# A change to a kernel

A Trainium2 kernel in raw Bass. Each change is traced through the code before it is run; then its result is given, and at the end why.

## The inputs

The reference program's inputs, by name, type and shape:

~~~text
x: float32 [3125, 64]
src: int32 [53125]
dst: int32 [53125]
edge_attr_64: float32 [53125, 64]
edge_weight: float32 [53125]
node_vec1: float32 [3125, 1]
node_vec1_n2: float32 [3125, 1]
L1_gnn_qTrans: float32 [64, 64]
L1_gnn_kTrans: float32 [64, 64]
L1_gnn_vTrans: float32 [64, 64]
L2_gnn_W_self: float32 [64, 64]
L2_gnn_b_self: float32 [64]
L2_gnn_W_neigh: float32 [64, 64]
L2_gnn_b_neigh: float32 [64]
L3_gnn_ps_w: float32 [1, 64]
~~~

## The kernel

This version passes the check below. Parts that the changes do not touch are left out, as marked.

~~~python
import concourse.bass as bass
from concourse import mybir
from contextlib import ExitStack
F32, F16, BF16, I32 = mybir.dt.float32, mybir.dt.float16, mybir.dt.bfloat16, mybir.dt.int32
SIZE = {F32: 4, I32: 4, F16: 2, BF16: 2}
ALU, ACT, AX = mybir.AluOpType, mybir.ActivationFunctionType, mybir.AxisListType
N, E, D = 3125, 53125, 64
P = 125
T = N // P
J = E // P
HEADS, HD = 4, D // 4
M1 = D + HEADS
TB = 7
NBANK = -(-T // TB)
K0, ALPHA, EPS = 10, 0.1, 1e-5
CJ = 25
ROUND = 12582912.0
L = 128
C = T + 1
Q = T * C
QT = -(-Q // L)
GSCALE = 4096.0
CH = 4
NCH = -(-T // CH)
JT = J // T
JP = JT + 1
BT = 5
W2 = 2 * C
JH = 9
TA = 14
AG = [4] * 6 + [2]
KG = [14, 12]
SU = 5
OW = L
CP = C // 2
def graph_net(nc, x, src, dst, edge_attr, edge_weight, cj, ci,
              wq, wk, wv, w_self, b_self, w_neigh, b_neigh, ps_w, out):
    ctx = ExitStack()
    with ctx:
        def sb(name, shape, dt=F32):
            return ctx.enter_context(nc.sbuf_tensor(name, shape, dt))
        def sem(name):
            return ctx.enter_context(nc.semaphore(name))
        g_table = nc.dram_tensor("g_table", [N, D], F32).ap()
        kv_table = nc.dram_tensor("kv_table", [N, 2 * D], F32).ap()
        slot_rows = nc.dram_tensor("slot_rows", [3, Q * L], BF16).ap()
        w_table = nc.dram_tensor("w_table", [L * Q, 2], F32).ap()
        edge_place = nc.dram_tensor("edge_place", [E, 3], F32).ap()
        xs = sb("xs", [P, T, D])
        h_room = sb("h_room", [L, C * M1])
        h = h_room[0:P, 0:T * D].rearrange("p (t f) -> p t f", t=T)
        base_room = sb("base_room", [L, C * D])
        base = base_room[0:P, 0:T * D].rearrange("p (t f) -> p t f", t=T)
        hl_room = sb("hl_room", [L, 2 * KG[0] * OW])
        part_room = sb("part_room", [L, 2 * Q])
        part = part_room[:, 0:2 * CH * P].rearrange("p (a n) -> p a n", a=2)
        sl_h = sb("sl_h", [L, Q], F16)
        dl_h = sb("dl_h", [L, Q], F16)
        sls_h = sb("sls_h", [L, Q], F16)
        slot_i = sb("slot_i", [P, J], I32)
        wpa = sb("wpa", [P, J, 2])
# ... lines 62 to 68 left out
        coef = sb("coef", [P, T])
        cjs = sb("cjs", [P, T])
        cis = sb("cis", [P, T])
        wqkv = sb("wqkv", [D, 3 * D])
        w2raw = sb("w2raw", [D, 2 * D])
        w2 = sb("w2", [2 * D, D])
        bias2 = sb("bias2", [1, 2 * D])
        psw = sb("psw", [P, D])
        ident = sb("ident", [L, L])
        ones = sb("ones", [L, L])
        pair = sb("pair", [L, D])
        ones_b = sb("ones_b", [L, 1], BF16)
        lane_i = sb("lane_i", [L, 1], I32)
        lane = sb("lane", [L, 1])
        iota_h = sb("iota_h", [L, Q], F16)
        rep2 = sb("rep2", [L, OW, 2], F16)
        flag = sb("flag", [1, 1], I32)
        top = sb("top", [L, 3])
        top_r = sb("top_r", [L, 3])
        top_g = sb("top_g", [3, 4])
        top_cj = sb("top_cj", [L, 1])
        s_idx = sb("s_idx", [P, 2, SU], I32)
        s_val = sb("s_val", [P, 2, SU, 2])
        arena = sb("arena", [L, -(-T * N // 2)])
        class Carver:
            def __init__(self, at=0):
                self.at = at
            def __call__(self, shape, dt=F32):
                n = 1
                for d in shape[1:]:
                    n *= d
                words = -(-n * SIZE[dt] // 4)
                v = arena[0:shape[0], self.at:self.at + words]
                self.at += words
                assert self.at <= -(-T * N // 2)
                if dt != F32:
                    v = v.bitcast(dt)
                v = v[:, 0:n]
                if len(shape) == 3:
                    v = v.rearrange("p (a b) -> p a b", a=shape[1])
                if len(shape) == 4:
                    v = v.rearrange("p (a b c) -> p a b c", a=shape[1], b=shape[2])
                return v
        adj = arena[0:P, :].bitcast(F16)[:, 0:T * N].rearrange("p (s d) -> p s d", s=T)
        hl = hl_room[:, 0:2 * T * D].bitcast(F16).rearrange("p (a t f) -> p a t f", a=2, t=T)
        rowbc = hl_room[0:P, 0:C * L].bitcast(BF16).rearrange("p (e n) -> p e n", e=2)
        rowT = part_room[:, 0:3 * QT * L // 2].bitcast(BF16).rearrange("p (e c r) -> p e c r", e=3, c=QT)
        wsl = part_room[:, :].rearrange("p (q c) -> p q c", c=2)
        adj_oh = [[hl_room[:, (2 * g + e) * KG[0] * OW // 2:(2 * g + e) * KG[0] * OW // 2 + n * OW // 2].bitcast(BF16)
                   .rearrange("p (a r b) -> p a r b", a=n // 2, b=2) for e in range(2)] for g, n in enumerate(KG)]
        ea_in = hl_room[0:P, 0:2 * CJ * D].rearrange("p (b j f) -> p b j f", b=2, j=CJ)
        cv = Carver()
        src_i, dst_i = cv([P, J], I32), cv([P, J], I32)
        src_f, dst_f = cv([P, J]), cv([P, J])
        st, dt_ = cv([P, J]), cv([P, J])
        s_l, d_l = cv([P, J]), cv([P, J])
        same, last_run = cv([P, J], F16), cv([P, J], F16)
        hits = cv([P, T, J], F16)
        runs = cv([P, T, J], F16)
        picked = cv([P, T, J], F16)
        rank, over, tmp_j = cv([P, J]), cv([P, J]), cv([P, J])
        place = cv([P, J, 3])
        edge_i, first_t = cv([P, J], I32), cv([P, J])
        placed = cv([BT * JT, T // BT, P * 3])
        lane_c, col_c = cv([P, T, JP], F16), cv([P, T, JP], F16)
        load_i = cv([P, J], I32)
        load_c = cv([P, T, JP], BF16)
        rep_s = cv([P, L, JP], F16)
        iota_i = cv([L, Q], I32)
        edge_w = cv([P, J])
# ... lines 139 to 150 left out
        cv = Carver()
        agg = cv([P, NBANK * TB, M1])
        node_end = cv.at
        kvs = cv([P, T, 3 * D])
        hT = cv([D, T, P])
        cv = Carver(node_end)
        cat = cv([P, T, 2 * D])
        catT = cv([2 * D, T, P])
        cv = Carver(node_end + T * 3 * D + T * P)
# ... lines 160 to 165 left out
        idx_s, idx_d = cv([P, 1], I32), cv([P, 1], I32)
        rows, rows_q = cv([P, 2 * D]), cv([P, D])
        qk, att, att2, msg = cv([P, D]), cv([P, HEADS]), cv([P, HEADS]), cv([P, M1])
        zeros = cv([P, 512])
        cv = Carver(arena.shape[1] - T * 3 * M1 - T * 3 * D - 8)
        edge_end = cv.at
        sums = cv([P, T, 3 * M1])
        parts = cv([P, T, 2, 3 * D], F16)
        cv = Carver()
        G1 = cv([L, 2, C, 3 * D])
        G1m = [cv([L, C, M1]), h_room[:, :].rearrange("p (c f) -> p c f", c=C)]
        logit = cv([L, C, HEADS])
        msg1 = cv([L, 2, C, 3 * M1], BF16)
        prod = base_room[:, :].rearrange("p (c f) -> p c f", c=C)
        ohT = cv([P, 2, 2, C * L], BF16)
        ohd_words = cv([L, 2, CP * OW * 2], BF16)
        ohd = [ohd_words[:, g].rearrange("p (a r b) -> p a r b", a=CP, b=2) for g in range(2)]
        assert cv.at <= edge_end
        cv = Carver()
        msgf = cv([L, 2, C, D])
        msg2 = cv([L, 2, C, 2 * D], F16)
        assert cv.at <= 2 * C * 3 * D
        def pairs(lanes, n):
            return lanes.rearrange("p (a b) -> p a b", b=2).unsqueeze(2).to_broadcast([L, n // 2, OW, 2])
        def nodes(n):
            return rep2[:, :, :].unsqueeze(1).to_broadcast([L, n // 2, OW, 2])
        ps = ctx.enter_context(nc.psum_tensor("ps", [L, 8, 512], F32))
        acc = ps[:, 2:2 + NBANK, :]
        class Sems(dict):
            def __missing__(self, name):
                self[name] = sem(name)
                return self[name]
        S = Sems()
        block = ctx.enter_context(nc.Block())
        PASSES = ["deg"] + ["l0"] * K0 + ["l1", "l2", "l3"]
        WIDTH = {"deg": 1, "l0": D, "l1": M1, "l2": D, "l3": D}
        GROUPS = {"l1": [2] * (C // 2), "l2": [7, 6, 6, 7], "l3": [7, 6, 6, 7]}
        RING = 6
        BANKS = [0, 1, 6, 7]
        PLAN = [(stage, owners[(a // per) % len(owners)], a, min(per, n - a))
                for stage, n, per, owners in (("l1_h", T, 4, "va"), ("l1_qkv", T, 2, "va"), ("l2_cat", T, 4, "va"),
                                              ("l2_w", 1, 1, "v"), ("l2_out", T, 8, "v"))
                for a in range(0, n, per)]
        def turn(g):
            return sum(p[1] == PLAN[g][1] for p in PLAN[:g + 1])
        def fill(stage, emit):
            for g, (name, owner, first, n) in enumerate(PLAN):
                if name == stage:
                    if g >= len(BANKS):
                        nc.tensor.wait_ge(S["taken_" + PLAN[g - len(BANKS)][1]], turn(g - len(BANKS)))
                    for k in range(n):
                        last = emit(first + k, k, n, BANKS[g % len(BANKS)])
                    last.then_inc(S["bank_full"], 1)
        def take(eng, me, stage, copy):
            for g, (name, owner, first, n) in enumerate(PLAN):
                if name == stage and owner == me:
                    eng.wait_ge(S["bank_full"], g + 1)
                    copy(first, n, BANKS[g % len(BANKS)]).then_inc(S["taken_" + me], 1)
        def all_taken(eng, stage):
            for g, (name, owner, first, n) in enumerate(PLAN):
                if name == stage and not any(p[0:2] == (stage, owner) for p in PLAN[g + 1:]):
                    eng.wait_ge(S["taken_" + owner], turn(g))
        def path(eng):
            eng.wait_ge(S["flag_ready"], 1)
            return eng.value_load(flag[0:1, 0:1], min_val=0, max_val=1)
        LAST = 4
        ROOMS = {"l1": 1, "l2": 2, "l3": 2}
# ... lines 233 to 276 left out
                def body(d, par, on):
                    if 0 in on:
                        for e, tab in enumerate(tables):
                            room = e if p == "l1" else par
                            sp.wait_ge(S["l1_first" if p == "l1" and e == 0 else p + "_ohT"], d + 1)
                            sp.dma_start(rowbc[:, room], slot_rows[tab, bass.ds(d * (C * L), C * L)].partition_broadcast(P)
                                         ).then_inc(S[p + f"_row{room}"], 16)
# ... lines 284 to 328 left out
        def _(pool):
# ... lines 330 to 332 left out
            pool.memset(ones[:, :], 1.0).then_inc(S["pool_step"], 1)
            pool.memset(ones_b[:, :], 1.0).then_inc(S["pool_step"], 1)
            pool.memset(zero_c, 0.0).then_inc(S["pool_step"], 1)
            pool.memset(earlier, 1.0).then_inc(S["pool_step"], 1)
# ... lines 337 to 351 left out
            for c in range(J // CJ):
                chunk = ea_in[:, c % 2]
                pool.wait_ge(S[f"ea_in{c % 2}"], 16 * (c // 2 + 1))
                pool.tensor_tensor(chunk, chunk, psw[:, :].unsqueeze(1).to_broadcast([P, CJ, D]), ALU.mult).then_inc(S["ea_mult"], 1)
                pool.wait_ge(S["ea_mult"], c + 1)
                w = D // 2
# ... lines 358 to 364 left out
            def gathers(n, p):
                k = 2 if p == "l1" else 1
                pool.wait_ge(S["table_in"], 16 * (n if p == "l0" else n + 1))
                with pool.Fori(0, J) as j:
                    pool.wait_ge(S["idx_ready"], n * J + 1 + j)
                    pool.sem_inc(S["gather_turn"], 1)
                    if p == "l1":
                        pool.indirect_dma_start(rows, None, kv_table, bass.IndirectOffsetOnAxis(idx_s, 0)).then_inc(S[f"gathered{n}"], 16)
                        pool.indirect_dma_start(rows_q, None, g_table, bass.IndirectOffsetOnAxis(idx_d, 0)).then_inc(S[f"gathered{n}"], 16)
                    else:
                        pool.indirect_dma_start(rows[:, 0:D], None, g_table, bass.IndirectOffsetOnAxis(idx_s, 0)).then_inc(S[f"gathered{n}"], 16)
            with pool.If(way < 1):
                pool.wait_ge(S["pa_ready"], 1)
                pool.wait_ge(S["w_cleared"], 16)
                def place_weights(g, half, used):
                    if used is not None:
                        pool.wait_ge(S[f"w_out{half}"], used * (16 * SU))
                        pool.sem_inc(S["place_turn"], 1)
                    at = 0 if used is None else used
                    pool.tensor_copy(s_idx[:, half], slot_i[:, bass.ds(g * SU, SU)]).then_inc(S[f"w_copied{half}"], 1)
                    pool.tensor_copy(s_val[:, half], wpa[:, bass.ds(g * SU, SU), :]).then_inc(S[f"w_copied{half}"], 1)
                    pool.wait_ge(S[f"w_copied{half}"], at * 2 + 2)
                    pool.sem_inc(S["place_turn"], 1)
                    for u in range(SU):
                        pool.indirect_dma_start(w_table, bass.IndirectOffsetOnAxis(s_idx[:, half, u:u + 1], 0), s_val[:, half, u], None
                                                ).then_inc(S[f"w_out{half}"], 16)
                place_weights(0, 0, None)
                place_weights(1, 1, None)
# ... lines 393 to 399 left out
                def layer1(s, par, on):
                    if 3 in on:
                        pool.wait_ge(S["l1_mid"], s - 2)
                        m, o = G1m[1 - par], msg1[:, 1 - par]
                        pool.tensor_tensor(o[:, :, 2 * M1:], m, o[:, :, M1:2 * M1], ALU.subtract).then_inc(S["l1_low"], 1)
                    if 2 in on:
                        pool.wait_ge(S["l1_high"], s - 1)
                        m, o = G1m[par], msg1[:, par]
                        pool.tensor_tensor(m, m, o[:, :, 0:M1], ALU.subtract).then_inc(S["l1_left"], 1)
# ... lines 409 to 411 left out
                    def layer23(s, par, on):
                        if 2 in on:
                            pool.wait_ge(S[p + "_high"], s - 1)
                            pool.tensor_tensor(msg2[:, par, :, D:], msgf[:, par], msg2[:, par, :, 0:D], ALU.subtract
                                               ).then_inc(S[p + "_low"], 1)
# ... lines 417 to 428 left out
        def _(act):
            def std_of_var(n):
                act.wait_ge(S["var_ready"], n)
                act.activation(std[:, :], var[:, :], ACT.Sqrt).then_inc(S["std_ready"], 1)
            def edge_layer(p):
# ... lines 434 to 441 left out
                def body(s, par, on):
                    def rows(a, b):
                        for m in range(a, b):
                            act.wait_ge(S["l1_gath"], (s - 1) * ng + (2 * ng + m + 1))
                            if m == 0:
                                act.wait_ge(S["l1_val"], s)
                            act.activation(G1[:, 1 - par, 2 * m:2 * m + 2, :],
                                           ps[:, m % RING, 0:2 * 3 * D].rearrange("p (c f) -> p c f", c=2),
                                           ACT.Copy).then_inc(S["l1_rows"], 1)
                    if p == "l1":
                        if 1 in on:
                            rows(0, RING)
                        if 3 in on:
                            act.wait_ge(S["l1_left"], s - 2)
                            act.activation(msg1[:, 1 - par, :, M1:2 * M1], G1m[1 - par], ACT.Copy).then_inc(S["l1_mid"], 1)
                        if 2 in on:
                            act.wait_ge(S["l1_logit"], s - 1)
                            act.wait_ge(S["l1_low"], s - 1)
                            act.activation(G1m[par][:, :, D:M1], logit, ACT.Exp).then_inc(S["l1_exp"], 1)
                        if 1 in on:
                            rows(RING, ng)
                        if 2 in on:
                            act.wait_ge(S["l1_val"], s + 1)
                            act.wait_ge(S["l1_scat"], s - 1)
                            act.activation(msg1[:, par, :, 0:M1], G1m[par], ACT.Copy).then_inc(S["l1_high"], 1)
                    elif 2 in on:
                        act.wait_ge(S[p + "_low"], s - 1)
                        act.wait_ge(S[p + "_gath"], (s - 2) * ng + 3 * ng)
                        for k in range(groups[-1]):
                            c = C - groups[-1] + k
                            last = act.activation(msgf[:, par, c, :], ps[:, ng - 1, k * D:(k + 1) * D], ACT.Copy,
                                                  scale=wsl[:, bass.ds((s - 2) * C + c, 1), 0 if p == "l2" else 1])
                        last.then_inc(S[p + "_last_rows"], 1)
                        act.wait_ge(S[p + "_last_rows"], s)
                        act.wait_ge(S[p + "_rows"], (s - 1) * (ng - 1) + (ng - 1))
                        act.wait_ge(S[p + "_scat"], s - 1)
                        act.activation(msg2[:, par, :, 0:D], msgf[:, par], ACT.Copy).then_inc(S[p + "_high"], 1)
                    if 4 in on:
                        act.wait_ge(S[p + "_scat"], s - 1)
                        act.activation(sums[:, bass.ds(s - 4, 1), 0:m1], ps[0:P, RING + par, 0:m1].unsqueeze(1),
                                       ACT.Copy).then_inc(S[p + "_sums"], 1)
                tile_steps(act, body)
            way = path(act)
            with act.If(way < 1):
                act.dma_start(edge_place.rearrange("(p j) c -> p (j c)", p=P), place.rearrange("p j c -> p (j c)")
                              ).then_inc(S["place_out"], 16)
                act.activation(rep_s, iota_h[0:P, 0:L].unsqueeze(2).to_broadcast([P, L, JP]), ACT.Copy).then_inc(S["rep_ready"], 1)
                act.wait_ge(S["place_out"], 16)
                act.dma_start(placed, edge_place.rearrange("(b r p) c -> r b (p c)", r=BT * JT, p=P)).then_inc(S["place_back"], 16)
            std_of_var(1)
            with act.If(way < 1):
                act.wait_ge(S["ln0_done"], 1)
                act.activation(rep2[:, :, :], iota_h[:, 0:OW].unsqueeze(2).to_broadcast([L, OW, 2]), ACT.Copy).then_inc(S["rep_ready"], 1)
                for e in range(3):
                    for hlf in range(2):
                        act.wait_ge(S["rowT_ps"], 2 * e + hlf + 1)
                        n = min(4, QT - 4 * hlf)
                        for c in range(4 * hlf, 4 * hlf + n):
                            k = min(L, Q - c * L)
                            last = act.activation(rowT[0:k, e, c, :], ps[0:k, 2 + 2 * e + hlf, (c % 4) * L:(c % 4 + 1) * L], ACT.Copy)
                        last.then_inc(S["rowT_ready"], 1)
                act.wait_ge(S["ea_used"], J // CJ)
                act.activation(wpa[:, :, 1], wpa[:, :, 1], ACT.Sigmoid).then_inc(S["pa_ready"], 1)
                act.sem_inc(S["adj_taken"], 6)
                with act.Fori(0, T) as d:
                    for g in range(6):
                        act.wait_ge(S["adj_mm"], d * 7 + (g + 8))
                        act.activation(adj[:, 4 * g:4 * g + 4, bass.ds(d * P, P)],
                                       ps[0:P, g, 0:4 * P].rearrange("p (s d) -> p s d", s=4), ACT.Copy).then_inc(S["adj_taken"], 1)
            std_of_var(2)
            with act.If(way < 1):
                act.wait_ge(S["g_ready"], 1)
                act.activation(base, h, ACT.Copy, scale=ALPHA).then_inc(S["base_ready"], 1)
                act.sem_inc(S["mains_taken"], NCH)
                def chunks(i):
                    for u in range(2):
                        for c in range(NCH):
                            n = u * NCH + c
                            act.wait_ge(S["mains"], i * (2 * NCH) + (n + 1))
                            act.wait_ge(S["combined"], i * (2 * NCH) + (n + 1))
                            w = min(CH, T - CH * c) * P
                            act.activation(part[:, n % 2, 0:w], ps[:, c, 0:w], ACT.Copy).then_inc(S["mains_taken"], 1)
                act.wait_ge(S["rows_out"], 96)
                with act.Fori(0, K0 // 2) as i:
# ... lines 526 to 545 left out
            with act.If(way < 1):
                act.wait_ge(S["scaled"], 2)
                act.activation(parts[:, :, 0, 0:D], h, ACT.Copy, scale=GSCALE).then_inc(S["high_ready"], 1)
                edge_layer("l2")
            act.wait_ge(S["l2_done"], 1)
            act.activation(cat[:, :, 0:D], h, ACT.Copy).then_inc(S["cat_norm"], 1)
            take(act, "a", "l2_cat", lambda t, n, b: act.activation(
                catT[:, t:t + n, :], ps[:, b, 0:n * P].rearrange("p (t n) -> p t n", t=n), ACT.Copy))
            std_of_var(5)
            with act.If(way < 1):
                act.wait_ge(S["scaled"], 3)
                act.activation(parts[:, :, 0, 0:D], h, ACT.Copy, scale=top_r[0:P, 0:1]).then_inc(S["high_ready"], 1)
                edge_layer("l3")
        @block.vector
        def _(vec):
            steps = [0]
            def step(ins):
                steps[0] += 1
                ins.then_inc(S["vec_step"], 1)
                vec.wait_ge(S["vec_step"], steps[0])
            class Chain:
                def __init__(self, name):
                    self.name, self.n = name, 0
                def __call__(self, ins, at=None):
                    self.n += 1
                    ins.then_inc(S[self.name], 1)
                    vec.wait_ge(S[self.name], self.n if at is None else at + self.n)
            def per_node(v):
                return v[:, :].unsqueeze(2).to_broadcast([P, T, D])
            n_norms = [0]
            def std_from_act():
                n_norms[0] += 1
                vec.wait_ge(S["std_ready"], n_norms[0])
            def layer_norm(weight=None):
                step(vec.tensor_reduce(mean[:, :], xs[:, :, :], AX.X, ALU.add))
                step(vec.tensor_scalar(mean[:, :], mean[:, :], 1.0 / D, None, ALU.mult))
                step(vec.tensor_tensor(h[:, :, :], xs[:, :, :], per_node(mean), ALU.subtract))
                step(vec.tensor_tensor(base[:, :, :], h[:, :, :], h[:, :, :], ALU.mult))
                step(vec.tensor_reduce(var[:, :], base[:, :, :], AX.X, ALU.add))
                vec.tensor_scalar(var[:, :], var[:, :], 1.0 / D, EPS, ALU.mult, ALU.add).then_inc(S["var_ready"], 1)
                std_from_act()
                step(vec.reciprocal(rstd[:, :], std[:, :]))
                if weight is not None:
                    step(vec.tensor_tensor(rstd[:, :], rstd[:, :], weight[:, :], ALU.mult))
                step(vec.scalar_tensor_tensor(h[:, :, :], h[:, :, :], 0.0, per_node(rstd), ALU.max, ALU.mult))
            taken, chained = [0], [0]
            def gather_aggregate(p):
# ... lines 593 to 595 left out
                with vec.Fori(0, J) as j:
                    vec.wait_ge(S["scattered"], b + j + 1)
                    here, there, here_f = (g_src, g_dst, g_srcf) if p == "l1" else (g_dst, g_src, g_dstf)
                    vec.tensor_copy(idx_d, here[:, bass.ds(j, 1)])
                    vec.tensor_copy(idx_s, there[:, bass.ds(j, 1)]).then_inc(S["idx_ready"], 1)
                    vec.tensor_scalar(hit, node_f, here_f[:, bass.ds(j, 1)], None, ALU.is_equal).then_inc(S["hit_ready"], 1)
                    if p == "deg":
                        vec.memset(msg[:, 0:1], 1.0).then_inc(S["msg_ready"], 1)
# ... lines 604 to 607 left out
                    if p == "l2":
                        vec.tensor_scalar(msg[:, 0:D], rows[:, 0:D], g_w[:, bass.ds(j, 1)], None, ALU.mult).then_inc(S["msg_ready"], 1)
                    if p == "l3":
                        vec.tensor_scalar(msg[:, 0:D], rows[:, 0:D], g_pa[:, bass.ds(j, 1)], None, ALU.mult).then_inc(S["msg_ready"], 1)
                    if p == "l1":
                        vec.tensor_tensor(qk, rows[:, 0:D], rows_q, ALU.mult).then_inc(S["qk_step"], 1)
# ... lines 614 to 618 left out
                        vec.tensor_tensor(msg[:, 0:D].rearrange("p (a d) -> p a d", a=HEADS),
                                          rows[:, D:].rearrange("p (a d) -> p a d", a=HEADS),
                                          msg[:, D:M1].unsqueeze(2).to_broadcast([P, HEADS, HD]), ALU.mult).then_inc(S["msg_ready"], 1)
                taken[0] += 1
                vec.wait_ge(S["scattered"], taken[0] * J + 1)
# ... lines 624 to 628 left out
            def low_part(done, x_ap, scale, a, chain):
                vec.wait_ge(S["high_ready"], done)
                chain(vec.scalar_tensor_tensor(parts[:, :, 1, a:a + D], x_ap, scale, parts[:, :, 0, a:a + D], ALU.mult, ALU.subtract))
            tops = [0]
            def spread_top(n, k, dest, chain):
                tops[0] += 1
                vec.sem_inc(S["top_go"], 1)
                vec.wait_ge(S["top_T"], tops[0])
                chain(vec.tensor_reduce(top_g[0:k, 3:4], ps[0:k, 0, 0:n], AX.X, ALU.max))
                chain(vec.tensor_scalar(top_g[0:k, 3:4], top_g[0:k, 3:4], 1e-30, None, ALU.max))
                vec.tensor_scalar(top_g[0:k, 0:k], ident[0:k, 0:k], top_g[0:k, 3:4], None, ALU.mult).then_inc(S["top_d"], 1)
                vec.wait_ge(S["top_all"], tops[0])
                chain(vec.tensor_copy(dest, ps[:, 1, 0:k]))
            def edge_layer(p, chain):
                ng = len(GROUPS[p])
                ends = 2 if p == "l1" else 1
                lanes = sls_h if p == "l1" else dl_h
                if p == "l1":
                    vec.sem_inc(S["l1_val"], 2)
                else:
                    vec.sem_inc(S[p + "_rows"], ng - 1)
                def ohT_of(s, par, e):
                    if e == 0:
                        vec.wait_ge(S[p + "_gath"], s * ng + ng)
                    if p == "l1":
                        vec.wait_ge(S[f"l1_row{e}"], s * 16 + 16)
                    else:
                        vec.wait_ge(S[p + f"_row{par}"], s * 8 + (16 - 8 * par))
                    done = vec.tensor_scalar(ohT[:, par, e], rowbc[:, e if p == "l1" else par], lane[0:P, :], None, ALU.is_equal)
                    done.then_inc(S[p + "_ohT" if e == ends - 1 else "l1_first"], 1)
                def ohd_of(s, par):
                    vec.wait_ge(S[p + "_scat"], s - 1)
                    vec.tensor_tensor(ohd[par], nodes(C), pairs(lanes[:, bass.ds((s - 2) * C, C)], C),
                                      ALU.is_equal).then_inc(S[p + "_ohd"], 1)
                def layer1(s, par, on):
                    if 2 in on:
                        vec.wait_ge(S["l1_rows"], (s - 1) * ng + ng)
                        vec.tensor_tensor(prod, G1[:, par, :, 0:D], G1[:, par, :, 2 * D:], ALU.mult).then_inc(S["l1_step"], 1)
                    if 0 in on:
                        ohT_of(s, par, 0)
                    if 2 in on:
                        vec.wait_ge(S["l1_step"], (s - 2) * 3 + 1)
                        vec.tensor_reduce(logit.rearrange("p c a -> p (c a)"),
                                          prod.rearrange("p c (a d) -> p (c a) d", a=HEADS), AX.X, ALU.add).then_inc(S["l1_step"], 1)
                    if 0 in on:
                        ohT_of(s, par, 1)
                    if 2 in on:
                        vec.wait_ge(S["l1_step"], (s - 2) * 3 + 2)
                        vec.tensor_scalar(logit, logit, top_r[:, 0:1], -10.0, ALU.mult, ALU.max).then_inc(S["l1_step"], 1)
                        vec.wait_ge(S["l1_step"], (s - 2) * 3 + 3)
                        vec.tensor_scalar(logit, logit, 10.0, None, ALU.min).then_inc(S["l1_logit"], 1)
                        vec.wait_ge(S["l1_exp"], s - 1)
                        vec.tensor_tensor(G1m[par][:, :, 0:D].rearrange("p c (a d) -> p c a d", a=HEADS),
                                          G1[:, par, :, D:2 * D].rearrange("p c (a d) -> p c a d", a=HEADS),
                                          G1m[par][:, :, D:M1].unsqueeze(3).to_broadcast([L, C, HEADS, HD]), ALU.mult
                                          ).then_inc(S["l1_val"], 1)
                        ohd_of(s, par)
                def layer23(s, par, on):
                    if 2 in on:
                        vec.wait_ge(S[p + "_low"], s - 1)
                        c = 0
                        for m, n in enumerate(GROUPS[p][:-1]):
                            vec.wait_ge(S[p + "_gath"], (s - 2) * ng + (2 * ng + m + 1))
                            w = wsl[:, bass.ds((s - 2) * C + c, n), 0 if p == "l2" else 1]
                            vec.tensor_tensor(msgf[:, par, c:c + n, :], ps[:, m, 0:n * D].rearrange("p (c f) -> p c f", c=n),
                                              w.unsqueeze(2).to_broadcast([L, n, D]), ALU.mult).then_inc(S[p + "_rows"], 1)
                            c += n
                    if 0 in on:
# ... lines 697 to 785 left out
            with vec.If(way < 1):
# ... lines 787 to 791 left out
                def column(c):
                    return ps[0:P, c, 0:J].rearrange("p (t k) -> p t k", k=JT)
# ... lines 794 to 796 left out
                fast(vec.tensor_copy(load_c[:, :, 0:JT], load_i.bitcast(F32).rearrange("p (t k) -> p t k", k=JT)))
                vec.wait_ge(S["rep_ready"], 1)
                def sort_tile(t, par):
                    def over(tab, n):
                        return tab[:, bass.ds(t, 1), :].to_broadcast([P, n, JP])
                    vec.wait_ge(S["to_slot"], t + 1)
                    vec.tensor_tensor(hit_col, rep_s[:, 0:W2, :], over(col_c, W2), ALU.is_equal).then_inc(S["hit_col"], 1)
                    vec.wait_ge(S["sorted"], t + 1)
                    vec.tensor_tensor(to_lane[:, par], rep_s, over(lane_c, L), ALU.is_equal).then_inc(S["to_lane"], 1)
                    vec.wait_ge(S["hit_col"], t + 1)
                    vec.tensor_tensor(to_col[:, par], hit_col, over(load_c, W2), ALU.mult).then_inc(S["to_slot"], 1)
# ... lines 808 to 820 left out
                fast(vec.tensor_copy(dl, bits_b))
                fast(vec.tensor_scalar(sl, sl, -1.0, None, ALU.add))
                fast(vec.tensor_scalar(bits, sl, -1.0, None, ALU.is_equal))
                fast(vec.tensor_tensor(dl, dl, bits, ALU.subtract))
                vec.tensor_copy(sl_h[:, :], sl)
                vec.tensor_copy(dl_h[:, :], dl)
                for tab, tab_s in ((sl, sl_s), (dl, dl_s)):
                    by_tile = tab[:, :].rearrange("p (d c) -> p c d", c=C)
                    vec.tensor_copy(tab_s[:, :, 0:T], by_tile[:, 0:T, :])
                    fast(vec.tensor_copy(tab_s[:, :, T], by_tile[:, T, :]))
                fast(vec.tensor_copy(sls_h[:, :].rearrange("p (s c) -> p s c", c=C), sl_s))
                vec.sem_inc(S["slots_ready"], 1)
                def one_hots(d, half):
                    c, n = sum(KG[:half]), KG[half]
                    for e, lanes in enumerate((sl_h, dl_h)):
                        vec.tensor_tensor(adj_oh[half][e], nodes(n), pairs(lanes[:, bass.ds(d * C + c, n)], n),
                                          ALU.is_equal).then_inc(S["adj_oh"], 1)
                def finish(d, used):
                    vec.wait_ge(S["adj_mm"], used)
                    vec.tensor_copy(adj[:, T - 1, bass.ds(d * P, P)], ps[0:P, 6, 0:P]).then_inc(S["adj_last"], 1)
                    vec.tensor_copy(deg[:, bass.ds(d, 1)], ps[0:P, 7, 0:1])
                    vec.wait_ge(S["adj_last"], d + 1)
                    vec.wait_ge(S["adj_taken"], d * 6 + 12)
                    here = adj[:, bass.ds(d, 1), bass.ds(d * P, P)].rearrange("p s d -> p (s d)")
                    vec.tensor_tensor(here, here, ps[0:P, 6, P:2 * P], ALU.add).then_inc(S["adj_done"], 1)
                vec.wait_ge(S["rep_ready"], 2)
                vec.wait_ge(S["ea_used"], J // CJ)
                one_hots(0, 0)
                one_hots(0, 1)
                with vec.Fori(0, T - 1) as i:
                    vec.wait_ge(S["adj_used"], i + 1)
                    one_hots(i + 1, 0)
                    finish(i, i * 7 + 14)
                    one_hots(i + 1, 1)
                finish(T - 1, (T - 1) * 7 + 14)
                vec.wait_ge(S["adj_done"], T + 1)
                fast(vec.tensor_scalar(deg[:, :], deg[:, :], 1.0, None, ALU.max))
            with vec.Else():
                gen = Chain("gen_step")
                vec.sem_inc(S["g_src_free"], 1)
                vec.sem_inc(S["scattered"], 1)
# ... lines 862 to 866 left out
                for c in range(J // CJ):
                    vec.wait_ge(S[f"g_ea_in{c % 2}"], 16 * (c // 2 + 1))
                    ea_c = ea[:, c % 2].rearrange("p (j f) -> p j f", j=CJ)
                    gen(vec.tensor_tensor(ea_c, ea_c, psw[:, :].unsqueeze(1).to_broadcast([P, CJ, D]), ALU.mult))
                    vec.tensor_reduce(g_z[:, c * CJ:(c + 1) * CJ], ea_c, AX.X, ALU.add).then_inc(S["g_ea_used"], 1)
                vec.wait_ge(S["g_ea_used"], J // CJ)
# ... lines 873 to 993 left out
        def _(pe):
# ... lines 995 to 1011 left out
            def spread_top(n, k, src_ap, i):
                pe.wait_ge(S["top_go"], i)
                pe.transpose(ps[0:k, 0, 0:n], src_ap, ident[0:n, 0:n]).then_inc(S["top_T"], 1)
                pe.wait_ge(S["top_d"], i)
                pe.matmul(ps[:, 1, 0:k], ones[0:k, :], top_g[0:k, 0:k], start=True, stop=True).then_inc(S["top_all"], 1)
            def edge_layer(p, n_parts):
                groups = GROUPS[p]
                ng = len(groups)
                w = 3 * D if p == "l1" else D
                m1 = 3 * M1 if p == "l1" else 2 * D
                pe.sem_inc(S[p + "_gath"], 2 * ng)
                pe.sem_inc(S[p + "_scat"], 2)
                pe.wait_ge(S["parts_ready"], n_parts)
                def gather(t, par, m, c, n):
                    if m == 0:
                        pe.wait_ge(S[p + "_ohT"], t + (ROOMS[p] + 1))
                    prev = m - RING + 1 + ng if m >= RING else max(k for k in range(ng) if k % RING == m) + 1
                    if p == "l1":
                        pe.wait_ge(S[p + "_rows"], t * ng + prev)
# ... lines 1031 to 1034 left out
                    for k in range(c, c + n):
                        o = (k - c) * w
                        a, b = (D, 3 * D) if p == "l1" else (0, D)
                        for i in range(2):
                            rhs = parts[:, k, i, a:b] if k < T else \
                                parts[:, bass.ds(t, 1), i, a:b].rearrange("p t f -> p (t f)")
                            last = pe.matmul(ps[:, m % RING, o:o + b - a], ohT[:, par, 0, k * L:(k + 1) * L], rhs,
                                             start=(i == 0), stop=(i == 1))
                        if p == "l1":
                            for i in range(2):
                                rhs = parts[:, bass.ds(t, 1), i, 0:D].rearrange("p t f -> p (t f)")
                                last = pe.matmul(ps[:, m % RING, o + 2 * D:o + w], ohT[:, par, 1, k * L:(k + 1) * L], rhs,
                                                 start=(i == 0), stop=(i == 1))
                    last.then_inc(S[p + "_gath"], 1)
                def scatter(t, par, c, n):
                    if c == 0:
                        pe.wait_ge(S[p + "_ohd"], t + 1)
                        pe.wait_ge(S[p + "_low"], t + 3)
                        pe.wait_ge(S[p + "_sums"], t + 1)
                    for k in range(c, c + n):
                        last = pe.matmul(ps[:, RING + par, 0:m1], ohd[par][:, k // 2, :, k % 2],
                                         msg1[:, par, k, :] if p == "l1" else msg2[:, par, k, :],
                                         start=(k == 0), stop=(k == C - 1))
                    if c + n == C:
                        last.then_inc(S[p + "_scat"], 1)
                def body(s, par, on):
                    c = 0
                    if 4 in on and p != "l1":
                        scatter(s - 4, par, 0, C)
                    for m, n in enumerate(groups):
                        if 1 in on:
                            gather(s - 1, 1 - par, m, c, n)
                        if 4 in on and p == "l1" and m == RING - 1:
                            scatter(s - 4, par, 0, C)
                        c += n
                tile_steps(pe, body)
            pe.wait_ge(S["pool_step"], 13)
            pe.wait_ge(S["first_d"], 1)
            pe.matmul(ps[0:P, 0, 0:P], ones[0:P, 0:P], first_d, start=True, stop=True).then_inc(S["first_ps"], 1)
            pe.wait_ge(S["link_ready"], 1)
            pe.matmul(ps[0:P, 1, 0:T], link_m, run_end, start=True, stop=True).then_inc(S["carry_ps"], 1)
            pe.wait_ge(S["bad_ready"], 1)
            pe.matmul(ps[0:1, 2, 0:1], run_end[:, 0:1], ones[0:P, 0:1], start=True, stop=True).then_inc(S["bad_ps"], 1)
            way = path(pe)
            with pe.If(way < 1):
# ... lines 1080 to 1086 left out
                pe.sem_inc(S["sorted"], 2)
                pe.matmul(ps[:, 3, 0:TA * C], zero_c[:, 0:L], zero_c[:, 0:TA * C], start=True, stop=True)
                pe.matmul(ps[:, 4, 0:(T - TA + 1) * C], zero_c[:, 0:L], zero_c[:, 0:(T - TA + 1) * C], start=True, stop=True)
                def sort_tile(t, par, early, late):
                    pe.wait_ge(S["to_slot"], t + 2)
                    pe.wait_ge(S["to_lane"], t + 1)
                    for k in range(JT):
                        first, bank = early if k < JH else late
                        o = first * C if bank == 3 else (first - (TA - 1)) * C
                        last = pe.matmul(ps[:, bank, bass.ds(o, W2)], to_lane[:, par, :, k], to_col[:, par, :, k],
                                         start=False, stop=True, skip_group_check=True)
                    last.then_inc(S["sorted"], 1)
                sort_tile(0, 0, (0, 3), (0, 3))
# ... lines 1100 to 1105 left out
                        sort_tile(i * 2 + (TA + u), (TA + u) % 2, (i * 2 + (TA + u - 1), 4), (i * 2 + (TA + u), 4))
                sort_tile(T - 1, (T - 1) % 2, (T - 2, 4), (T - 2, 4))
                pe.wait_ge(S["slots_ready"], 1)
                for e, tab in enumerate((sl, dl_s.rearrange("p s c -> p (s c)"), sl_s.rearrange("p s c -> p (s c)"))):
                    for c in range(QT):
                        k = min(L, Q - c * L)
                        last = pe.transpose(ps[0:k, 2 + 2 * e + c // 4, (c % 4) * L:(c % 4 + 1) * L], tab[:, c * L:c * L + k], ident[:, :])
                        if c in (3, QT - 1):
                            last.then_inc(S["rowT_ps"], 1)
                pe.wait_ge(S["rowT_ready"], 6)
                pe.sem_inc(S["adj_mm"], 7)
                pe.sem_inc(S["adj_done"], 1)
                with pe.Fori(0, T) as d:
                    def degree(k):
                        half, at = (0, k) if k < KG[0] else (1, k - KG[0])
                        return pe.matmul(ps[:, 7, 0:1], adj_oh[half][1][:, at // 2, :, at % 2], ones_b[:, :], start=(k == 0), stop=(k == C - 1))
                    k = 0
                    for g, n in enumerate(AG):
                        if g < 6:
                            pe.wait_ge(S["adj_taken"], d * 6 + (g + 1))
                        for j in range(n):
                            half, at = (0, k) if k < KG[0] else (1, k - KG[0])
                            if at == 0:
                                pe.wait_ge(S["adj_oh"], d * 4 + (2 * half + 2))
                            last = pe.matmul(ps[:, g, j * P:(j + 1) * P], adj_oh[half][0][:, at // 2, :, at % 2],
                                             adj_oh[half][1][:, at // 2, 0:P, at % 2], start=True, stop=True)
                            if k == KG[0] - 1:
                                pe.wait_ge(S["adj_done"], d + 1)
                                for e in range(KG[0]):
                                    last = degree(e)
                                last.then_inc(S["adj_used"], 1)
                            elif k >= KG[0]:
                                last = degree(k)
                            k += 1
                        last.then_inc(S["adj_mm"], 1)
                pe.sem_inc(S["combined"], 2)
                def combine(n, odd, c):
                    pe.wait_ge(S["mains_taken"], n + (NCH + 1))
                    pe.wait_ge(S["sums_read"], n + 1)
                    for k in range(min(CH, T - CH * c)):
                        last = pe.matmul(ps[0:P, 7, k * D:(k + 1) * D], part[:, odd, k * P:(k + 1) * P], pair[:, :], start=True, stop=True)
                    last.then_inc(S["combined"], 1)
                def iteration(n, u, first):
                    for c in range(NCH):
# ... lines 1150 to 1159 left out
                        if c:
                            combine(n + (c - 1), (u + c - 1) % 2, c - 1)
                iteration(0, 0, True)
                with pe.Fori(0, K0 // 2 - 1) as i:
                    for u in range(2):
# ... lines 1165 to 1191 left out
            def outputs(t, k, n, b):
                if k == 0:
                    pe.matmul(ps[0:P, b, 0:n * D].rearrange("p (t n) -> p t n", t=n), ones[0:1, 0:P],
                              bias2[:, 0:D].unsqueeze(1).to_broadcast([1, n, D]), start=True, stop=True)
                return pe.matmul(ps[0:P, b, k * D:(k + 1) * D], catT[:, t, :], w2[:, :],
                                 start=False, stop=True, skip_group_check=True)
# ... lines 1198 to 1203 left out
_INS = ['x', 'src', 'dst', 'edge_attr_64', 'edge_weight', 'node_vec1', 'node_vec1_n2', 'L1_gnn_qTrans',
        'L1_gnn_kTrans', 'L1_gnn_vTrans', 'L2_gnn_W_self', 'L2_gnn_b_self', 'L2_gnn_W_neigh',
        'L2_gnn_b_neigh', 'L3_gnn_ps_w']
def kernel(**inputs):
# ... lines 1208 to 1213 left out
    for name in _INS:
        a = _np.ascontiguousarray(inputs[name])
        arrays[f"in_{name}_dram"] = a
        args.append(nc.dram_tensor(f"in_{name}_dram", a.shape, _mybir.dt.from_np(a.dtype), kind="ExternalInput").ap())
    args.append(nc.dram_tensor("out_dram", (N, D), F32, kind="ExternalOutput").ap())
# ... lines 1219 to 1222 left out
~~~

## The check

Each version is built for the chip and then run in the instruction-level simulator with its race detector on. The run must end, and the outputs must be finite and agree with the reference within bounds. A version can fail by a data race, a semaphore race, a deadlock, NaN or inf, wrong values, a read of memory that it has not written, or a refusal by the build. The simulator fills memory that was never written with NaN and refuses most reads of bytes that still belong to an earlier tile.

## Change 1, to the kernel above

~~~diff
--- before.py
+++ after.py
@@ -32,7 +32,6 @@
 KG = [14, 12]
 SU = 5
 OW = L
-CP = C // 2
 def graph_net(nc, x, src, dst, edge_attr, edge_weight, cj, ci,
               wq, wk, wv, w_self, b_self, w_neigh, b_neigh, ps_w, out):
     ctx = ExitStack()
@@ -81,7 +80,7 @@
         lane_i = sb("lane_i", [L, 1], I32)
         lane = sb("lane", [L, 1])
         iota_h = sb("iota_h", [L, Q], F16)
-        rep2 = sb("rep2", [L, OW, 2], F16)
+        lane_cols = sb("lane_cols", [L, 2, 2, C])
         flag = sb("flag", [1, 1], I32)
         top = sb("top", [L, 3])
         top_r = sb("top_r", [L, 3])
@@ -115,7 +114,7 @@
         rowT = part_room[:, 0:3 * QT * L // 2].bitcast(BF16).rearrange("p (e c r) -> p e c r", e=3, c=QT)
         wsl = part_room[:, :].rearrange("p (q c) -> p q c", c=2)
         adj_oh = [[hl_room[:, (2 * g + e) * KG[0] * OW // 2:(2 * g + e) * KG[0] * OW // 2 + n * OW // 2].bitcast(BF16)
-                   .rearrange("p (a r b) -> p a r b", a=n // 2, b=2) for e in range(2)] for g, n in enumerate(KG)]
+                   .rearrange("p (c r) -> p c r", c=n) for e in range(2)] for g, n in enumerate(KG)]
         ea_in = hl_room[0:P, 0:2 * CJ * D].rearrange("p (b j f) -> p b j f", b=2, j=CJ)
         cv = Carver()
         src_i, dst_i = cv([P, J], I32), cv([P, J], I32)
@@ -178,17 +177,12 @@
         msg1 = cv([L, 2, C, 3 * M1], BF16)
         prod = base_room[:, :].rearrange("p (c f) -> p c f", c=C)
         ohT = cv([P, 2, 2, C * L], BF16)
-        ohd_words = cv([L, 2, CP * OW * 2], BF16)
-        ohd = [ohd_words[:, g].rearrange("p (a r b) -> p a r b", a=CP, b=2) for g in range(2)]
+        ohd = cv([L, 2, C, OW], BF16)
         assert cv.at <= edge_end
         cv = Carver()
         msgf = cv([L, 2, C, D])
         msg2 = cv([L, 2, C, 2 * D], F16)
         assert cv.at <= 2 * C * 3 * D
-        def pairs(lanes, n):
-            return lanes.rearrange("p (a b) -> p a b", b=2).unsqueeze(2).to_broadcast([L, n // 2, OW, 2])
-        def nodes(n):
-            return rep2[:, :, :].unsqueeze(1).to_broadcast([L, n // 2, OW, 2])
         ps = ctx.enter_context(nc.psum_tensor("ps", [L, 8, 512], F32))
         acc = ps[:, 2:2 + NBANK, :]
         class Sems(dict):
@@ -491,7 +485,6 @@
             std_of_var(1)
             with act.If(way < 1):
                 act.wait_ge(S["ln0_done"], 1)
-                act.activation(rep2[:, :, :], iota_h[:, 0:OW].unsqueeze(2).to_broadcast([L, OW, 2]), ACT.Copy).then_inc(S["rep_ready"], 1)
                 for e in range(3):
                     for hlf in range(2):
                         act.wait_ge(S["rowT_ps"], 2 * e + hlf + 1)
@@ -658,8 +651,11 @@
                     done.then_inc(S[p + "_ohT" if e == ends - 1 else "l1_first"], 1)
                 def ohd_of(s, par):
                     vec.wait_ge(S[p + "_scat"], s - 1)
-                    vec.tensor_tensor(ohd[par], nodes(C), pairs(lanes[:, bass.ds((s - 2) * C, C)], C),
-                                      ALU.is_equal).then_inc(S[p + "_ohd"], 1)
+                    vec.tensor_copy(lane_cols[:, par, 0], lanes[:, bass.ds((s - 2) * C, C)]).then_inc(S[p + "_cols"], 1)
+                    vec.wait_ge(S[p + "_cols"], s - 1)
+                    for k in range(C):
+                        last = vec.tensor_scalar(ohd[:, par, k], iota_h[:, 0:OW], lane_cols[:, par, 0, k:k + 1], None, ALU.is_equal)
+                    last.then_inc(S[p + "_ohd"], 1)
                 def layer1(s, par, on):
                     if 2 in on:
                         vec.wait_ge(S["l1_rows"], (s - 1) * ng + ng)
@@ -833,8 +829,12 @@
                 def one_hots(d, half):
                     c, n = sum(KG[:half]), KG[half]
                     for e, lanes in enumerate((sl_h, dl_h)):
-                        vec.tensor_tensor(adj_oh[half][e], nodes(n), pairs(lanes[:, bass.ds(d * C + c, n)], n),
-                                          ALU.is_equal).then_inc(S["adj_oh"], 1)
+                        vec.tensor_copy(lane_cols[:, half, e, 0:n], lanes[:, bass.ds(d * C + c, n)]).then_inc(S["adj_cols"], 1)
+                    vec.wait_ge(S["adj_cols"], d * 4 + (2 * half + 2))
+                    for e in range(2):
+                        for k in range(n):
+                            last = vec.tensor_scalar(adj_oh[half][e][:, k], iota_h[:, 0:OW], lane_cols[:, half, e, k:k + 1], None, ALU.is_equal)
+                        last.then_inc(S["adj_oh"], 1)
                 def finish(d, used):
                     vec.wait_ge(S["adj_mm"], used)
                     vec.tensor_copy(adj[:, T - 1, bass.ds(d * P, P)], ps[0:P, 6, 0:P]).then_inc(S["adj_last"], 1)
@@ -843,7 +843,6 @@
                     vec.wait_ge(S["adj_taken"], d * 6 + 12)
                     here = adj[:, bass.ds(d, 1), bass.ds(d * P, P)].rearrange("p s d -> p (s d)")
                     vec.tensor_tensor(here, here, ps[0:P, 6, P:2 * P], ALU.add).then_inc(S["adj_done"], 1)
-                vec.wait_ge(S["rep_ready"], 2)
                 vec.wait_ge(S["ea_used"], J // CJ)
                 one_hots(0, 0)
                 one_hots(0, 1)
@@ -1052,7 +1051,7 @@
                         pe.wait_ge(S[p + "_low"], t + 3)
                         pe.wait_ge(S[p + "_sums"], t + 1)
                     for k in range(c, c + n):
-                        last = pe.matmul(ps[:, RING + par, 0:m1], ohd[par][:, k // 2, :, k % 2],
+                        last = pe.matmul(ps[:, RING + par, 0:m1], ohd[:, par, k],
                                          msg1[:, par, k, :] if p == "l1" else msg2[:, par, k, :],
                                          start=(k == 0), stop=(k == C - 1))
                     if c + n == C:
@@ -1118,7 +1117,7 @@
                 with pe.Fori(0, T) as d:
                     def degree(k):
                         half, at = (0, k) if k < KG[0] else (1, k - KG[0])
-                        return pe.matmul(ps[:, 7, 0:1], adj_oh[half][1][:, at // 2, :, at % 2], ones_b[:, :], start=(k == 0), stop=(k == C - 1))
+                        return pe.matmul(ps[:, 7, 0:1], adj_oh[half][1][:, at], ones_b[:, :], start=(k == 0), stop=(k == C - 1))
                     k = 0
                     for g, n in enumerate(AG):
                         if g < 6:
@@ -1127,8 +1126,8 @@
                             half, at = (0, k) if k < KG[0] else (1, k - KG[0])
                             if at == 0:
                                 pe.wait_ge(S["adj_oh"], d * 4 + (2 * half + 2))
-                            last = pe.matmul(ps[:, g, j * P:(j + 1) * P], adj_oh[half][0][:, at // 2, :, at % 2],
-                                             adj_oh[half][1][:, at // 2, 0:P, at % 2], start=True, stop=True)
+                            last = pe.matmul(ps[:, g, j * P:(j + 1) * P], adj_oh[half][0][:, at],
+                                             adj_oh[half][1][:, at, 0:P], start=True, stop=True)
                             if k == KG[0] - 1:
                                 pe.wait_ge(S["adj_done"], d + 1)
                                 for e in range(KG[0]):
~~~

### Trace

1. Hunks in diff order.
 - `CP` is deleted.
 - `rep2` [L,128,2] F16 gives way to `lane_cols` [L,2,2,26] F32.
 - `adj_oh` views over `hl_room` change from (a r b) to (c r).
 - `ohd` becomes `cv([L, 2, C, OW], BF16)`; `pairs` and `nodes` are deleted.
 - ScalarE loses the `rep2` activation and its second `rep_ready` increment.
 - `ohd_of` copies 26 lane columns to F32, waits on the new `p + "_cols"`, then issues 26 `tensor_scalar` compares; only the last increments `_ohd`.
 - `one_hots` does the same with `adj_cols`, per half and table.
 - The vector wait `rep_ready >= 2` is removed.
 - The PE operands in scatter, `degree` and the adjacency matmul are re-indexed.

2. Space and views. `rep2` took 128*2*2 = 512 bytes per partition; `lane_cols` takes 2*2*26*4 = 416, so SBUF use shrinks. The old `ohd_words` was 2*13*128*2 = 6656 BF16 elements, 3328 words. The new `ohd` is 2*26*128 = 6656 elements, also 3328 words, so `cv.at` is unmoved and the assert still holds. The carver's four-dimensional branch splits (2,26,128) properly.

3. `adj_oh` slices begin at words 0, 896, 1792 and 2688. For n=14 the length is 14*64 = 896 words, or 1792 BF16 = 14*128. For n=12 it is 768 words = 12*128 elements. The last ends at 3456 of 3584. With c=n, r is 128 in each, and no two slices overlap.

4. Do the one-hot values and their readers agree? Formerly element (a, r, b) compared node r with lane 2a+b, and PE read `[:, k // 2, :, k % 2]`. Now row k compares `iota_h[:, 0:OW]` with lane column k, and PE reads `[:, at]` or `ohd[:, par, k]`. Both give [128 slots, 128 nodes] for the same k. The moving operand `[:, at, 0:P]` is [128,125] and fits `ps[:, g, j * P:(j + 1) * P]`. For k=13, half is 0 and at is 13; for k=14, half is 1 and at is 0; for k=25, at is 11 of 12. All are in bounds, and `degree(k)` uses the same split.

5. Are the operands legal? `tensor_scalar` reads F16 SBUF, takes a [128,1] fp32 pointer and writes BF16. The Trainium skill's VectorE page describes a [P,1] operand read at its own dtype and converted. Lane numbers up to 127 and -1 are exact in F16 and F32, and 0/1 in BF16. `iota_h` and `lane_cols` both start at partition 0, so no quadrant difference arises. The dynamic slice stays only in the `tensor_copy`, where `[L, 26]` meets `[L, 26]` (or n meets n); the pointer offsets are static because `par`, `half` and `k` are Python numbers.

6. Read after write on `lane_cols`. Is a pointer scalar read stale, as the Trainium skill's VectorE page warns for back-to-back operations? In `ohd_of` the copy increments `p + "_cols"` and `vec.wait_ge(S[p + "_cols"], s - 1)` follows. At s=2 (tile 0) the count is 1 and the wait 1; at s=14, 13 and 13; at s=26 (tile 24), 25 and 25. The name contains `p`, so each of l1, l2 and l3 starts at 0. The engine waits for its own newest copy.

7. `adj_cols` counts. `one_hots(0,0)` makes two increments and waits for 2. `one_hots(0,1)` reaches 4 and waits for 0+2+2 = 4. In the loop at i=0, `one_hots(1,0)` reaches 6 and waits for 4+2; `one_hots(1,1)` reaches 8 and waits for 8. At i=11, d=12: counts 50 and 52, waits 50 and 52. At i=23, d=24: 98 and 100, waits 98 and 100. Exact on each trip, with increments only from the vector engine.

8. Overwrite of `lane_cols` while compares still read it. In the adjacency loop half 0 is rewritten after `adj_used >= i+1`; PE raised that after it waited `adj_oh >= 4i+2`, set by the last compares of half 0. Half 1 is rewritten after `finish(i, i * 7 + 14)`, whose `adj_mm` follows PE's wait `adj_oh >= 4i+4`. In `ohd_of`, `_scat >= s-1` with a head start of 2 means s-3 scatters, i.e. tile s-4, the previous owner of this `par`; that scatter waited `_ohd >= s-3`. The same waits protect the matrices from being rewritten under PE.

9. Does one increment on `last` cover 26 compares? The Trainium skill calls the VectorE queue strict FIFO, and the DRAIN section has the next operation start after the pipe empties. PE waits on the last compare of the batch. `adj_oh` still receives one increment per table: 2 per half, so PE's `d * 4 + (2 * half + 2)` is met after both tables. The count did not become 14 or 12, and `_ohd` remains one per tile for `t + 1`.

10. The lost `rep_ready >= 2`. What else did it order? It stood behind `ln0_done` and ScalarE's read of `iota_h`. The new compares read `iota_h` itself. Its writer is in an omitted line, but ScalarE reads it for `rep_s` before `rep_ready` 1, and the vector engine waits `rep_ready >= 1` before sorting, so the write precedes through that chain. `rep_s` covers 125 partitions while the compare needs 128; the deleted activation read all 128 of the same table, and ScalarE had no printed wait between the two reads except `ln0_done`, which is the vector engine's own progress point by its name. The rows 125-127 therefore were ready by that point as well.

11. `hl_room` reuse after that removal. `ea_in` held it, and `vec.wait_ge(S["ea_used"], J // CJ)` stays before `one_hots(0, 0)`. The row tables sit in `part_room`, so ScalarE's copies do not meet the early one-hots. Writes to `adj` in the arena wait for `adj_mm`, which PE starts only after `rowT_ready >= 6`; those waits are untouched. PE's first read of `adj_oh` waits for it.

12. Handover between phases. The first edge-layer write of `lane_cols` follows `adj_done >= T + 1`, and hence the matrices' compares. Between l1, l2 and l3, each layer's last scatters waited on the final `_ohd`, and normalisation lies between. The full body of `tile_steps` is left out; the printed indices s-2 and s-4 suffice for the counts. Four semaphore names are added; the total cannot be formed.

13. Weighing. No count, view or lifetime in the printed lines comes apart. The riskiest new access is the pointer-scalar read of `lane_cols`, closed by `vec.wait_ge(S[p + "_cols"], s - 1)` and `vec.wait_ge(S["adj_cols"], d * 4 + (2 * half + 2))`. Second is the direct read of `iota_h`, closed by `rep_ready >= 1` and `ln0_done`. The forecast is that the version passes, slower or faster being of no concern to the check.

Verdict before the run: it passes the check (chance of passing: 90 in 100).

### Result

The version passed the check. It also gave the right result on a Trainium2 chip.

## Why change 1 passed

A near version failed with a data race:

~~~text
RaceCondition: Single-core race (core 0)
WRITE(lane_cols) without proper synchronization with prior op READ(lane_cols) which is DVE instruction #220, but this WRITE is only synchronized with DVE instructions through #219.
Prior Instruction I-2613 : DVE TensorScalarPtr wait:S[adj_cols]>=2 out=[dt.bfloat16@hl_room_set:[[7168, 128], [1, 128]]] in=[dt.float16@iota_h_set:[[650, 128], [1, 128]], dt.float32@lane_cols_set:[[52, 128], [1, 1]]] op0=AluOpType.is_equal reverse0=False op1=AluOpType.bypass reverse1=False apply_transpose=False is_tensor_scalar_addr=False is_scalar_tensor_tensor=False is_tensor_tensor_scan=False negate_second_output=False 
[cut]
~~~

From that version to this one:

~~~diff
--- before.py
+++ after.py
@@ -81,5 +81,5 @@
         lane = sb("lane", [L, 1])
         iota_h = sb("iota_h", [L, Q], F16)
-        lane_cols = sb("lane_cols", [L, 2, C])
+        lane_cols = sb("lane_cols", [L, 2, 2, C])
         flag = sb("flag", [1, 1], I32)
         top = sb("top", [L, 3])
@@ -652,8 +652,8 @@
                 def ohd_of(s, par):
                     vec.wait_ge(S[p + "_scat"], s - 1)
-                    vec.tensor_copy(lane_cols[:, 0], lanes[:, bass.ds((s - 2) * C, C)]).then_inc(S[p + "_cols"], 1)
+                    vec.tensor_copy(lane_cols[:, par, 0], lanes[:, bass.ds((s - 2) * C, C)]).then_inc(S[p + "_cols"], 1)
                     vec.wait_ge(S[p + "_cols"], s - 1)
                     for k in range(C):
-                        last = vec.tensor_scalar(ohd[:, par, k], iota_h[:, 0:OW], lane_cols[:, 0, k:k + 1], None, ALU.is_equal)
+                        last = vec.tensor_scalar(ohd[:, par, k], iota_h[:, 0:OW], lane_cols[:, par, 0, k:k + 1], None, ALU.is_equal)
                     last.then_inc(S[p + "_ohd"], 1)
                 def layer1(s, par, on):
@@ -830,9 +830,9 @@
                     c, n = sum(KG[:half]), KG[half]
                     for e, lanes in enumerate((sl_h, dl_h)):
-                        vec.tensor_copy(lane_cols[:, e, 0:n], lanes[:, bass.ds(d * C + c, n)]).then_inc(S["adj_cols"], 1)
+                        vec.tensor_copy(lane_cols[:, half, e, 0:n], lanes[:, bass.ds(d * C + c, n)]).then_inc(S["adj_cols"], 1)
                     vec.wait_ge(S["adj_cols"], d * 4 + (2 * half + 2))
                     for e in range(2):
                         for k in range(n):
-                            last = vec.tensor_scalar(adj_oh[half][e][:, k], iota_h[:, 0:OW], lane_cols[:, e, k:k + 1], None, ALU.is_equal)
+                            last = vec.tensor_scalar(adj_oh[half][e][:, k], iota_h[:, 0:OW], lane_cols[:, half, e, k:k + 1], None, ALU.is_equal)
                         last.then_inc(S["adj_oh"], 1)
                 def finish(d, used):
~~~

The likeliest break was reuse of the new `lane_cols` scratch while earlier compares still read it. The near version had one slot per table, so `one_hots(0, 1)` copied into `lane_cols[:, e, 0:n]` right after the compares of `one_hots(0, 0)`. The wait on `adj_cols` ahead of that copy covers the copies of `one_hots(0, 0)`, not the compares that follow them. The message names I-2613, a compare with `wait:S[adj_cols]>=2`, as the unprotected read; the writer is not named, likely that second copy. The message gives the rule: on DVE too, a write needs synchronisation with the prior read.

Here `lane_cols[:, half, e, 0:n]` gives the halves disjoint columns. Half 0 is rewritten only after `vec.wait_ge(S["adj_used"], i + 1)`. PE raises that after its `adj_oh` wait of 4i+2, met by half 0's last compare. Half 1 is rewritten after `finish(i, i * 7 + 14)`, behind PE's wait of 4i+4.

In `ohd_of`, `par` does the same: `_scat >= s - 1`, with a head start of 2, means s-3 scatters, through tile s-4, the previous user of that slot; that scatter waited for `_ohd`. In l2 and l3 the near version's single slot there was covered only for tile s-4, not for tile s-3; the printed message does not show that pair.

The trace in hindsight. Step 8 decided it: both reuse chains recount correctly. Step 9 is false where it has "the next operation start after the pipe empties" in general: the VectorE page adds that an operation not held starts earlier, and that the gap is no visibility fence. Step 10 is false where it says that ScalarE had no printed wait between its two reads of `iota_h` except `ln0_done`: `act.wait_ge(S["place_out"], 16)` and the `var_ready` wait of `std_of_var(1)` also stand between them. Step 10 also rests on left-out lines: the writer of `iota_h` is not printed, and `ln0_done` is read "by its name"; the pass settles it in the simulator, and the chip result was right. Step 12 relies on normalisation between layers, partly in left-out lines. Step 13 ranks the read after the copy as riskiest; the near version broke on the rewrite.

To carry over. When a vector instruction is replaced by a copy into scratch plus compares that read it, check the next copy into the same slot against the last compare, not only the compare against its copy. Unless a wait or an explicit drain is added before that next copy, slots must be as many as the existing waits keep apart.
